# A change to a kernel

A Trainium2 kernel in raw Bass. Each change is traced through the code before it is run; then its result is given, and at the end why.

## The inputs

The reference program's inputs, by name, type and shape:

~~~text
x: float32 [64, 512, 512]
ctx_1024: float32 [64, 77, 512]
L0_xattn_Wq: float32 [512, 16, 32]
L0_xattn_Wk: float32 [512, 4, 32]
L0_xattn_Wv: float32 [512, 4, 32]
L0_xattn_Wo: float32 [32, 512]
L0_ffn_weight: float32 [512, 512]
L0_ffn_bias: float32 [512]
~~~

## The kernel

This version passes the check below. Parts that the changes do not touch are left out, as marked.

~~~python
from contextlib import ExitStack
import numpy as np
import concourse.bass as bass
from concourse import mybir
B, S, E = 64, 512, 512
CTX = 77
HEADS, GROUPS, D = 4, 4, 32
HD = HEADS * D
P = 128
EC = E // P
TPB = S // P
NP_ = B * TPB // 2
NT = B * TPB
SC = HEADS * CTX
VC = D + 2
HALF = P // 2
CHUNKS = 3
CR = -(-SC // CHUNKS)
STARTS = [min(c * CR, SC - P) for c in range(CHUNKS)]
CROWS = B * CTX
CT = CROWS // P
CLAST = CROWS - CT * P
XS = 4
UN = 2 * XS
GRP = NP_ // UN
SLOTS = 16
KEPT = SLOTS
RING = SLOTS // XS
ZEROED = 9
BR = 9
KFIRST = 8
CRING = 12
ORING = 8
WC = 2 * HD + HEADS
WQ_SUM, WQ_MEAN, WQ_CENTRE = 9, 14, 16
FW_SUM, FW_MEAN, FW_CUT, FW_TERN = 13, 19, 21, 22
BIAS_ROWS = 17
FW_T = FW_TERN + 4
KV_AHEAD = (14, 20)
X_AHEAD = (28, 32, 35, 38)
PROJ, ROPE, SCORE, VALUE, HEAD, RESID, STAT, RSTD = range(8)
EPS = 1e-5
MAGIC = float(12582912 + 0x6600)
HALF_OFFSET = 1536.0
ROPE_BASE = 10000.0
def segments():
    out = []
    for c, start in enumerate(STARTS):
        for h in range(HEADS):
            lo, hi = max(c * CR, CTX * h), min(c * CR + CR, SC, CTX * (h + 1))
            if lo < hi:
                assert c <= h <= c + 1
                out.append((c, lo - start, hi - lo, h, lo - CTX * h))
    return out
def build(nc, x, ctx_in, wq, wk, wv, wo, fw, fb, ident_d, qcos_d, qsin_d, kcos_d, ksin_d, out):
    F32, F32R = mybir.dt.float32, mybir.dt.float32r
    F16, BF16 = mybir.dt.float16, mybir.dt.bfloat16
    ALU, ACT, AX = mybir.AluOpType, mybir.ActivationFunctionType, mybir.AxisListType
    SEGS = segments()
    K_DMAS, V_DMAS = HEADS, len(SEGS)
# ... lines 61 to 64 left out
    with stack:
        def sb(name, shape, dt=F32):
            return stack.enter_context(nc.sbuf_tensor(name, shape, dt))
        def sem(name):
            return stack.enter_context(nc.semaphore(name))
        k_scr = nc.dram_tensor("k_scr", (P, CROWS), F32, kind="Internal").ap()
        v_scr = nc.dram_tensor("v_scr", (CROWS, HEADS, VC), F32, kind="Internal").ap()
        x_sb = sb("x_sb", [P, XS, TPB, E])
        with nc.sbuf_tensor("wkv_parts", [P, 2, EC, WC], F32R) as wkv_r, \
                nc.sbuf_tensor("cT_parts", [P, 2, 2, EC, P], F32R) as cT_parts:
            pass
        PARTS = 2 * EC * WC + 2 * 2 * EC * P
        x1_sb = sb("x1_sb", [P, SLOTS * TPB * E])
        xT_sb = sb("xT_sb", [P, 2, EC, P])
        q_sb = sb("q_sb", [P, 2 * HD])
        qa_sb = sb("qa_sb", [P, 2 * HD])
        qb_sb = sb("qb_sb", [P, 2 * HD])
        qr_sb = sb("qr_sb", [P, 2, 2 * HD])
        qT_sb = sb("qT_sb", [P, 2 * P])
        e_sb = sb("e_sb", [P, 2, 2, SC])
        pT_sb = sb("pT_sb", [P, 2, CHUNKS * P])
        pv_sb = sb("pv_sb", [P, 2, HEADS, VC])
        pw_sb = sb("pw_sb", [P, 2, HEADS, D + 1])
        pw2_sb = sb("pw2_sb", [P, 2, 2, D + 1])
        o_sb = sb("o_sb", [P, 2, HALF])
        oT_sb = sb("oT_sb", [P, P])
        sq_sb = sb("sq_sb", [P, E], BF16)
        k_blk = sb("k_blk", [P, 2, SC])
        v_blk = sb("v_blk", [P, 2, CHUNKS, HEADS, VC])
        bn_sb = sb("bn_sb", [P, 2, 6])
        mv_sb = sb("mv_sb", [P, UN, 2, 2])
# ... lines 96 to 111 left out
        qsin = sb("qsin", [P, TPB, D])
        wqs = sb("wqs", [P, EC, HD])
        wst = sb("wst", [P, E])
        wbar = sb("wbar", [P, D])
# ... lines 116 to 120 left out
        at = [PARTS]
        def early(*shape):
            n = int(np.prod(shape))
            v = x1_sb[:, at[0]:at[0] + n]
            at[0] += n
            names = "abcd"[:len(shape)]
            return v.rearrange(f"p ({' '.join(names)}) -> p {' '.join(names)}",
                               **{k: s for k, s in zip(names, shape)})
        wq_m = early(HD)
        wq_sb = early(EC, HEADS, GROUPS, D)
        wkv = early(EC, 2, HD)
        kcos = early(CT + 1, D)
        ksin = early(CT + 1, D)
        ctx_sb = early(CRING, E)
        wv_raw = wkv[:, :, 1, :].rearrange("p c (h d) -> p c h d", h=HEADS)
        cT_r = [cT_parts[:, m, :, :, :] for m in range(2)]
        ks_sb = early(2, HD)
        ka_sb = early(2, HD)
        kb_sb = early(2, HD)
        kr_sb = early(2, HD)
        kT_sb = early(ORING, P)
        v_sb = early(ORING, HEADS, VC)
        wvw = early(EC, HEADS, D)
        wvb = early(EC, HEADS)
# ... lines 145 to 152 left out
        fsum4 = early(EC)
        w16 = early(EC, E // 2).bitcast(F16)
        assert at[0] <= SLOTS * TPB * E
        qm_sb = x_sb[:, 3, :, :].rearrange("p (a b) e -> p a b e", a=2)
        q16T_sb = x_sb[:, 0, :, :].bitcast(F16).rearrange("p a (t c r) -> p (a t) c r", t=2, c=EC)
        u_sb = x_sb[:, 1, :, :]
        st_a = x_sb[:, 2, 0, 0:NT]
        xT_ps, y_ps, sc_ps, pT_ps = (
            stack.enter_context(nc.psum_tensor(n, [P, 2, 512], F32)) for n in ("xT_ps", "y_ps", "sc_ps", "pT_ps"))
        bank = [ps[:, n, :] for ps in (xT_ps, y_ps, sc_ps, pT_ps) for n in range(2)]
        def rows_of(ps, at0, n):
            return ps[:, :, at0:at0 + n * HALF].rearrange("p h (c r) -> p c h r", c=n)
        def scores_of(t):
            return sc_ps[:, :, t * SC // 2:(t + 1) * SC // 2].rearrange("p n (h a) -> p n h a", a=CTX)
        ident_in, ktable_in, krest_in, qtable_in = (
            sem(n) for n in ("ident_in", "ktable_in", "krest_in", "qtable_in"))
        wq_in, wkv_in, wo_in, wo_rest_in, fw_in, fb_in = (
            sem(n) for n in ("wq_in", "wkv_in", "wo_in", "wo_rest_in", "fw_in", "fb_in"))
        c_in = [sem(f"c_in{n}") for n in range(CRING)]
        k_out = [sem(f"k_out{n}") for n in range(ORING)]
        v_out = [sem(f"v_out{n}") for n in range(ORING)]
        x_in = [sem(f"x_in{n}") for n in range(UN)]
        k_in = [sem(f"k_in{n}") for n in range(2)]
        v_in = [sem(f"v_in{n}") for n in range(2)]
        x1_out = [sem(f"x1_out{n}") for n in range(XS)]
        x1_in = [sem(f"x1_in{n}") for n in range(XS)]
        y_out = [sem(f"y_out{n}") for n in range(XS)]
        zeroed = sem("zeroed")
        prep = sem("prep")
        wo_ready, fsum_ready, fsum_done, f_tern = (
            sem(n) for n in ("wo_ready", "fsum_ready", "fsum_done", "f_tern"))
        fT_done, fT_copied = sem("fT_done"), sem("fT_copied")
        cT_done, cT_copied, kv_done, kr_ready, v_copied, kT_done, kT_copied = (
            sem(n) for n in ("cT_done", "cT_copied", "kv_done", "kr_ready", "v_copied",
                             "kT_done", "kT_copied"))
        k_copied, k_mul = sem("k_copied"), sem("k_mul")
        whi_ready, wlo_ready, wvb_ready, clo_ready = (
            sem(n) for n in ("whi_ready", "wlo_ready", "wvb_ready", "clo_ready"))
        stats_ready, rs_ready = sem("stats_ready"), sem("rs_ready")
        xT_done, xT_copied_t, q_done, q_copied = (
            sem(n) for n in ("xT_done", "xT_copied_t", "q_done", "q_copied"))
        rope_mul, qr_ready, qT_done, qT_copied = (
            sem(n) for n in ("rope_mul", "qr_ready", "qT_done", "qT_copied"))
        sc_done, mx_ready, sub_done_t, exp_done_t = (
            sem(n) for n in ("sc_done", "mx_ready", "sub_done_t", "exp_done_t"))
        pT_done, pT_copied_t, pv_done, pv_copied = (
            sem(n) for n in ("pT_done", "pT_copied_t", "pv_done", "pv_copied"))
        rinv_ready, o_part, o_ready, wq_mean, wq_centred = (
            sem(n) for n in ("rinv_ready", "o_part", "o_ready", "wq_mean", "wq_centred"))
        wq_summed = sem("wq_summed")
        oT_done, oT_copied, y_done, added_t, sq_done, amax_done = (
            sem(n) for n in ("oT_done", "oT_copied", "y_done", "added_t", "sq_done", "amax_done"))
        bn_step, mv_ready, mean_ready = sem("bn_step"), sem("mv_ready"), sem("mean_ready")
        mid, var_ready, rs2_ready, scale_T, scale_row, scale_B, scale_ready, bias_ready = (
            sem(n) for n in ("mid", "var_ready", "rs2_ready", "scale_T", "scale_row", "scale_B",
                             "scale_ready", "bias_ready"))
        quant_01, quant_23, qT2_done, qT2_copied, ffn_done_t, scaled_t, sum_done_t = (
            sem(n) for n in ("quant_01", "quant_23", "qT2_done", "qT2_copied", "ffn_done_t", "scaled_t", "sum_done_t"))
        def at_least(eng, s, n):
            if isinstance(n, int) and n <= 0:
                return
            eng.wait_ge(s, n)
        def steps(eng, step):
            for k in range(UN):
                step(k, k, 0)
            with eng.Fori(1, GRP) as g:
                for k in range(UN):
                    step(g * UN + k, k, g)
            for k in range(RSTD):
                step(NP_ + k, k, GRP)
        def stage(i, k, g, lag):
            if isinstance(i, int) and not 0 <= i - lag < NP_:
                return None
            return i - lag, (k - lag) % UN, g + (k - lag) // UN
        def x1_at(kj, gj, t=None):
            off = (gj % RING) * (UN * 2 * E) + kj * 2 * E
            if t is None:
                return x1_sb[:, bass.ds(off, 2 * E)]
            return x1_sb[:, bass.ds(off + t * E, E)]
        def x1_turn(g, k):
            return ((g + (B - KEPT) // XS) % RING) * (XS * TPB * E) + k * TPB * E
        def stat_of(a, j, t, back):
            return a[:, bass.ds((j - SLOTS if back else j + B - KEPT) * TPB + t, 1)]
        def wv_cols(part):
            return wkv_r[:, part, :, HD:WC].rearrange("p c (h d) -> p c h d", h=HEADS)
        def wv_part(part):
            return wv_cols(part)[:, :, :, 0:D]
        def wv_mean(part):
            return wv_cols(part)[:, :, :, D]
        block = stack.enter_context(nc.Block())
        @block.sync
        def _(sp):
            for n in range(CRING):
                sp.dma_start(ctx_sb[:, n, :], ctx_rows[P * n:P * n + P, :]).then_inc(c_in[n], 16)
                if n == 0:
                    sp.dma_start(ident[:, :], ident_d).then_inc(ident_in, 16)
                    sp.dma_start(wkv[:, :, 0, :], wk.rearrange("(c p) n -> p c n", p=P)).then_inc(wkv_in, 16)
                    sp.dma_start(wkv[:, :, 1, :], wv.rearrange("(c p) n -> p c n", p=P)).then_inc(wkv_in, 16)
                elif n == 1:
                    sp.dma_start(kcos[:, 0:KFIRST, :], kcos_d[:, 0:KFIRST, :]).then_inc(ktable_in, 16)
                    sp.dma_start(ksin[:, 0:KFIRST, :], ksin_d[:, 0:KFIRST, :]).then_inc(ktable_in, 16)
                elif n == 3:
                    sp.dma_start(wo4[HALF:HALF + D, :], wo).then_inc(wo_rest_in, 16)
                elif n == 5:
                    sp.dma_start(kcos[:, KFIRST:CT + 1, :], kcos_d[:, KFIRST:CT + 1, :]).then_inc(krest_in, 16)
                    sp.dma_start(ksin[:, KFIRST:CT + 1, :], ksin_d[:, KFIRST:CT + 1, :]).then_inc(krest_in, 16)
            def x_load(b):
                for n in range(2):
                    sp.dma_start(x_sb[:, b, 2 * n:2 * n + 2, :], xv[b, :, 2 * n:2 * n + 2, :])\
                      .then_inc(x_in[2 * b + n], 16)
            def k_step(b, k):
                for h in range(HEADS):
                    sp.dma_start(k_blk[D * h:D * h + D, k % 2, CTX * h:CTX * h + CTX],
                                 k_scr[D * h:D * h + D, bass.ds(b * CTX, CTX)]).then_inc(k_in[k % 2], 16)
            def v_step(b, k, segs):
                for c, r, n, h, a in segs:
                    sp.dma_start(v_blk[r:r + n, k % 2, c, h, :], v_scr[bass.ds(b * CTX + a, n), h, :])\
                      .then_inc(v_in[k % 2], 16)
            def k_fetch(b, k):
                at_least(sp, sc_done, 2 * (b - 2) + 2)
                k_step(b, k)
            def v_fetch(b, k):
                at_least(sp, pv_done, 2 * (b - 2) + 2)
                v_step(b, k, SEGS)
            sp.wait_ge(zeroed, ZEROED)
# ... lines 278 to 319 left out
            def batch_step(b, k, g, store=True):
                for n in range(2):
                    at_least(sp, added_t, 4 * (b - XS) + 2 * n + 2)
                    sp.dma_start(x_sb[:, k, 2 * n:2 * n + 2, :].rearrange("p t e -> p (t e)"),
                                 xv[bass.ds(b, 1), :, 2 * n:2 * n + 2, :].rearrange("b p t e -> p (b t e)"))\
                      .then_inc(x_in[2 * k + n], 16)
                if store:
                    store_x1(b - XS, k, g - 1)
            def store_x1(b, k, g):
                sp.dma_start(ov[bass.ds(b, 1)].rearrange("b p t e -> p (b t e)"),
                             x1_sb[:, bass.ds((g % RING) * (XS * TPB * E) + k * TPB * E, TPB * E)])\
                  .then_inc(x1_out[k], 16)
# ... lines 332 to 344 left out
            def result_out(g, k, b):
                sp.wait_ge(sum_done_t, (g * XS + k) * TPB + TPB)
                sp.dma_start(ov[bass.ds(b, 1)].rearrange("b p t e -> p (b t e)"),
                             x1_sb[:, bass.ds(x1_turn(g, k), TPB * E)]).then_inc(y_out[k], 16)
            def x1_back(g, k):
                sp.wait_ge(y_out[k], (g - RING) * 16 + 16)
                sp.dma_start(x1_sb[:, bass.ds(x1_turn(g, k), TPB * E)],
                             ov[bass.ds(g * XS + k - SLOTS, 1)].rearrange("b p t e -> p (b t e)"))\
                  .then_inc(x1_in[k], 16)
            for k in range(XS):
                sp.wait_ge(x1_out[k], 16 * RING + 16 * ((B - KEPT) // XS))
            LAG = 2
# ... lines 357 to 374 left out
        def _(pool):
            pool.memset(ones_sb[:, :], 1.0).then_inc(zeroed, 1)
            pool.memset(v_sb[:, :, :, D + 1:D + 2], 1.0).then_inc(zeroed, 1)
            pool.memset(k_blk[:, :, :], 0.0).then_inc(zeroed, 1)
            pool.memset(v_blk[:, :, :, :, :], 0.0).then_inc(zeroed, 1)
            pool.memset(mhalf[:, :], -0.5).then_inc(zeroed, 1)
            pool.memset(bones[:, :], 0.0).then_inc(zeroed, 1)
# ... lines 382 to 385 left out
            def swapped(ap):
                return ap.rearrange("p (a b) -> p a b", b=2)[:, :, ::-1]
            def ctx_step(j, n, rows=P):
                pool.wait_ge(k_copied, j + 1)
# ... lines 390 to 406 left out
            def step(i, k, g):
                proj, rope, score, value, head, resid, stat, rstd = (stage(i, k, g, lag) for lag in range(RSTD + 1))
                if rope:
                    j, kj, gj = rope
                    at_least(pool, qr_ready, j)
                    pool.wait_ge(q_copied, j + 1)
                    half = slice(2 * (kj % 2), 2 * (kj % 2) + 2)
                    for table, dst in ((qcos, qa_sb), (qsin, qb_sb)):
                        pool.tensor_tensor(dst[:, :].rearrange("p (t h d) -> p t h d", t=2, h=HEADS),
                                           q_sb[:, :].rearrange("p (t h d) -> p t h d", t=2, h=HEADS),
                                           table[:, half, :].unsqueeze(2).broadcast_to([P, 2, HEADS, D]),
                                           ALU.mult).then_inc(rope_mul, 1)
# ... lines 419 to 430 left out
                if head:
                    j, kj, gj = head
                    pool.wait_ge(rinv_ready, j + 1)
                    pool.tensor_tensor(pw_sb[:, :, :, :].rearrange("p t h d -> p (t h) d"),
                                       pv_sb[:, :, :, 0:D + 1].rearrange("p t h d -> p (t h) d"),
                                       rinv_sb[:, :, :].rearrange("p t h -> p (t h)").unsqueeze(2)
                                       .broadcast_to([P, 2 * HEADS, D + 1]), ALU.mult).then_inc(o_part, 1)
# ... lines 438 to 455 left out
        @block.scalar
        def _(act):
            act.dma_start(wo4[0:D, :], wo).then_inc(wo_in, 16)
            act.wait_ge(wkv_in, 32)
            act.activation(wkv_r[:, 0, :, 0:HD], wkv[:, :, 0, :], ACT.Copy).then_inc(whi_ready, 1)
            act.activation(wv_part(0), wv_raw, ACT.Copy).then_inc(whi_ready, 1)
            def ctx_step(j, m, rows=P):
                act.wait_ge(cT_done, j + 1)
                at_least(act, kv_done, j - 1)
                act.activation(cT_r[m][:, 0, :, 0:rows],
                               bank[m][:, :].rearrange("p (c r) -> p c r", c=EC)[:, :, 0:rows],
                               ACT.Copy).then_inc(cT_copied, 1)
            def ctx_late(j, rows=P):
                m, n = j % 2, j % ORING
                act.wait_ge(kv_done, j + 1)
                at_least(act, k_mul, 2 * (j - 1))
                act.activation(ks_sb[0:rows, m, :], bank[2 + m][0:rows, 0:HD], ACT.Copy).then_inc(k_copied, 1)
                at_least(act, v_out[n], 16 * (j // ORING))
                act.activation(v_sb[0:rows, n, :, 0:D + 1],
                               bank[2 + m][0:rows, HD:WC].rearrange("p (h d) -> p h d", h=HEADS),
                               ACT.Copy).then_inc(v_copied, 1)
            def keys_out(j, rows=P):
                m, n = j % 2, j % ORING
                act.wait_ge(kT_done, j + 1)
                at_least(act, k_out[n], 16 * (j // ORING))
                act.activation(kT_sb[:, n, 0:rows], bank[4 + m][:, 0:rows], ACT.Copy).then_inc(kT_copied, 1)
            ctx_step(0, 0)
            for j in range(CT + 3):
                if j + 1 <= CT:
                    ctx_step(j + 1, (j + 1) % 2, P if j + 1 < CT else CLAST)
                if j <= CT:
                    ctx_late(j, P if j < CT else CLAST)
                if 0 <= j - 2 < CT:
                    keys_out(j - 2)
                o = (j - FW_T) // 3
                if (j - FW_T) % 3 == 0 and 0 <= o < EC:
                    act.wait_ge(fT_done, o + 1)
                    act.activation(wT[:, :, o * P:(o + 1) * P],
                                   bank[6 + o % 2][:, 0:E // 2].bitcast(F16).rearrange("p (c r) -> p c r", c=EC),
                                   ACT.Copy).then_inc(fT_copied, 1)
            def step(i, k, g):
                proj, rope, score, value, head, resid, stat, rstd = (stage(i, k, g, lag) for lag in range(RSTD + 1))
                def square(t):
                    j, kj, gj = stat
                    act.wait_ge(added_t, 2 * j + t + 1)
                    at_least(act, sq_done, 2 * j + t)
                    act.activation(sq_sb[:, :], x1_at(kj, gj, t), ACT.Square,
                                   accum_out=ssq[:, bass.ds(2 * j + t, 1)]).then_inc(sq_done, 1)
                if head:
                    j, kj, gj = head
                    act.wait_ge(pv_done, j + 1)
                    at_least(act, o_part, 2 * j)
                    act.activation(pv_sb[:, :, :, :].rearrange("p t h d -> p (t h d)"),
                                   bank[6][:, 0:2 * HEADS * VC], ACT.Copy).then_inc(pv_copied, 1)
                if score:
                    j, kj, gj = score
                    act.wait_ge(qT_done, j + 1)
                    if resid:
                        act.wait_ge(oT_done, resid[0] + 1)
                    at_least(act, sc_done, j)
                    act.activation(qT_sb[:, :].rearrange("p (c h r) -> p c h r", c=2, h=2), rows_of(sc_ps, SC, 2),
                                   ACT.Copy).then_inc(qT_copied, 1)
                if resid:
                    j, kj, gj = resid
                    act.wait_ge(oT_done, j + 1)
                    at_least(act, y_done, j)
                    act.activation(oT_sb[:, :].rearrange("p (c h r) -> p c h r", c=1, h=2), rows_of(sc_ps, SC + P, 1),
                                   ACT.Copy).then_inc(oT_copied, 1)
                if proj:
                    j, kj, gj = proj
                    act.wait_ge(xT_done, j + 1)
                    at_least(act, q_done, j)
                    for t in range(2):
                        act.activation(xT_sb[:, t, :, :].rearrange("p c (h r) -> p c h r", h=2),
                                       rows_of(xT_ps, t * E // 2, EC), ACT.Copy).then_inc(xT_copied_t, 1)
                    if isinstance(j, int) and j == 0:
                        keys_out(CT, CLAST)
                if value:
                    j, kj, gj = value
                    act.wait_ge(pT_done, j + 1)
                    at_least(act, pv_done, j)
                    for t in range(2):
                        act.activation(pT_sb[:, t, :].rearrange("p (c h r) -> p c h r", c=CHUNKS, h=2),
                                       rows_of(pT_ps, t * CHUNKS * HALF, CHUNKS), ACT.Copy).then_inc(pT_copied_t, 1)
                if stat:
                    square(0)
                if proj:
                    j, kj, gj = proj
                    act.wait_ge(q_done, j + 1)
                    at_least(act, rope_mul, 2 * j)
                    act.activation(q_sb[:, :], bank[0][:, 0:2 * HD], ACT.Copy).then_inc(q_copied, 1)
                if score:
                    j, kj, gj = score
                    act.wait_ge(rs_ready, j + 1)
                    for t in range(2):
                        act.wait_ge(sub_done_t, 2 * j + t + 1)
                        act.activation(e_sb[:, kj % 2, t, :], e_sb[:, kj % 2, t, :], ACT.Exp,
                                       scale=rs_sb[:, kj, t:t + 1]).then_inc(exp_done_t, 1)
                if stat:
                    square(1)
            steps(act, step)
            act.wait_ge(scale_ready, 1)
            act.wait_ge(mean_ready, NP_)
            def quantise(g, k, back):
                j = g * XS + k
                if back:
                    act.wait_ge(x1_in[k], (g - RING) * 16 + 16)
                at_least(act, qT2_done, 2 * j - 1)
                for t in range(2):
                    act.activation(qm_sb[:, 0, t, :], x1_sb[:, bass.ds(x1_turn(g, k) + t * E, E)], ACT.Copy,
                                   bias=MAGIC, scale=stat_of(rs2, j, t, back)).then_inc(quant_01, 1)
            def scale_out(g, k, back):
                j = g * XS + k
                for t in range(TPB):
                    act.wait_ge(ffn_done_t, 4 * j + t + 1)
                    at_least(act, sum_done_t, 4 * j + t - 3)
                    act.activation(u_sb[:, t, :], bank[4 + t][:, :], ACT.Identity,
                                   bias=stat_of(mean1, j, t, back), scale=cols[:, 6:7]).then_inc(scaled_t, 1)
            quantise(0, 0, False)
            for j in range(SLOTS):
                quantise((j + 1) // XS, (j + 1) % XS, j + 1 >= SLOTS)
                scale_out(j // XS, j % XS, False)
            with act.Fori(RING, B // XS - 1) as g:
                for k in range(XS):
                    quantise(g + (k + 1) // XS, (k + 1) % XS, True)
                    scale_out(g, k, True)
            for j in range(B - XS, B):
                if j + 1 < B:
                    quantise((j + 1) // XS, (j + 1) % XS, True)
                scale_out(j // XS, j % XS, True)
        @block.vector
        def _(dve):
            done = [0]
            def then(ins):
                done[0] += 1
                ins.then_inc(prep, 1)
                dve.wait_ge(prep, done[0])
            def low_ctx(j, m, rows=P):
                dve.wait_ge(cT_copied, j + 1)
                dve.tensor_tensor(cT_r[m][:, 1, :, 0:rows],
                                  bank[m][:, :].rearrange("p (c r) -> p c r", c=EC)[:, :, 0:rows],
                                  cT_r[m][:, 0, :, 0:rows].bitcast(F32), ALU.subtract).then_inc(clo_ready, 1)
            dve.wait_ge(wo_in, 16)
# ... lines 599 to 602 left out
            dve.wait_ge(fsum_done, 1)
            then(dve.tensor_copy(wbar[:, :], bank[6][:, 0:D]))
            dve.wait_ge(wkv_in, 32)
            then(dve.tensor_tensor(wvw, wv_raw, wbar[:, :].unsqueeze(1).unsqueeze(1).broadcast_to([P, EC, HEADS, D]),
# ... lines 607 to 610 left out
            dve.wait_ge(whi_ready, 2)
            dve.tensor_tensor(wkv_r[:, 1, :, 0:HD], wkv[:, :, 0, :], wkv_r[:, 0, :, 0:HD].bitcast(F32),
                              ALU.subtract).then_inc(wlo_ready, 1)
            dve.tensor_tensor(wv_part(1), wv_raw, wv_part(0).bitcast(F32), ALU.subtract).then_inc(wlo_ready, 1)
# ... lines 615 to 618 left out
            for t in range(2):
                rows = slice(t * HALF, t * HALF + D)
                if t == 1:
                    then(dve.tensor_reduce(wo_m[rows, :], wo4[rows, :], AX.X, ALU.add))
# ... lines 623 to 625 left out
            wq_groups = [wq_sb[:, :, :, g, :].rearrange("p c h d -> p (c h) d") for g in range(GROUPS)]
            wq_sum = wqs[:, :, :].rearrange("p c (h d) -> p (c h) d", h=HEADS)
            for j in range(CT + 3):
                if 1 <= j < CT:
# ... lines 630 to 644 left out
                if j == WQ_CENTRE:
                    dve.wait_ge(wq_mean, 1)
                    then(dve.tensor_scalar(wq_m[:, :], bank[6][:, 0:HD], 1.0 / E, None, ALU.mult))
                    dve.tensor_tensor(wqs[:, :, :], wqs[:, :, :], wq_m[:, :].unsqueeze(1).broadcast_to([P, EC, HD]),
                                      ALU.subtract).then_inc(wq_centred, 1)
                if j == BIAS_ROWS:
# ... lines 651 to 668 left out
                if j == FW_CUT:
                    dve.wait_ge(fsum_done, 2)
                    then(dve.tensor_scalar(cols[:, 1:2], bank[6][:, HD:HD + 1], 1.0 / (E * E), None, ALU.mult))
                    dve.tensor_scalar(cols[:, 2:3], cols[:, 1:2], 0.5, None, ALU.mult).then_inc(prep, 1)
                    done[0] += 1
# ... lines 674 to 683 left out
            def step(i, k, g):
                proj, rope, score, value, head, resid, stat, rstd = (stage(i, k, g, lag) for lag in range(RSTD + 1))
                if head:
                    j, kj, gj = head
                    dve.wait_ge(pv_copied, j + 1)
                    dve.reciprocal(rinv_sb[:, :, :], pv_sb[:, :, :, D + 1]).then_inc(rinv_ready, 1)
                if score:
                    j, kj, gj = score
# ... lines 692 to 711 left out
                if rope:
                    j, kj, gj = rope
                    for t in range(2):
                        dve.bn_aggr(mv_sb[:, kj, t, :], bn_sb[:, t, :]).then_inc(mv_ready, 1)
                if proj:
                    j, kj, gj = proj
                    dve.wait_ge(x_in[kj], gj * 16 + 16)
                    at_least(dve, mv_ready, 2 * j)
# ... lines 720 to 735 left out
                if rope:
                    j, kj, gj = rope
                    dve.wait_ge(mv_ready, 2 * j + 2)
                    dve.tensor_scalar(ve_sb[:, kj % 4, :], mv_sb[:, kj, :, 1], float(D), D * EPS, ALU.mult, ALU.add)\
                       .then_inc(stats_ready, 1)
                if proj:
                    j, kj, gj = proj
                    dve.bn_stats(bn_sb[:, 1, :], x_sb[:, kj // 2, 2 * (kj % 2) + 1, :]).then_inc(bn_step, 1)
            steps(dve, step)
            done[0] = 0
            def mids(ins):
                done[0] += 1
                ins.then_inc(mid, 1)
                dve.wait_ge(mid, done[0])
# ... lines 750 to 753 left out
            dve.wait_ge(scale_row, 1)
            dve.tensor_reduce(row_sb[0:1, 0:1], bank[0][0:1, 0:P], AX.X, ALU.max).then_inc(scale_B, 1)
            dve.wait_ge(scale_row, 2)
            mids(dve.tensor_scalar(cols[:, 4:5], bank[1][:, 0:1], 1.0 / 127.0, None, ALU.mult))
            dve.tensor_tensor(cols[:, 6:7], cols[:, 1:2], cols[:, 4:5], ALU.mult).then_inc(mid, 1)
            done[0] += 1
# ... lines 760 to 776 left out
            def unoffset(j, m):
                dve.wait_ge(qT2_done, 2 * j + m + 1)
                at_least(dve, ffn_done_t, 4 * j + 2 * m - 2)
                dve.tensor_scalar(q16T_sb[:, 2 * m:2 * m + 2, :, :],
                                  bank[m][:, :].bitcast(F16).rearrange("p (t c r) -> p t c r", t=2, c=EC),
                                  -HALF_OFFSET, None, ALU.add).then_inc(qT2_copied, 1)
            def add(g, k, t):
                dve.wait_ge(scaled_t, (g * XS + k) * TPB + t + 1)
                x1_tile = x1_sb[:, bass.ds(x1_turn(g, k) + t * E, E)]
                dve.tensor_tensor(x1_tile, x1_tile, u_sb[:, t, :], ALU.add).then_inc(sum_done_t, 1)
            def quantise(g, k, back):
                j = g * XS + k
                if back:
                    dve.wait_ge(x1_in[k], (g - RING) * 16 + 16)
                at_least(dve, qT2_done, 2 * j)
                for t in range(2):
                    dve.tensor_scalar(qm_sb[:, 1, t, :], x1_sb[:, bass.ds(x1_turn(g, k) + (2 + t) * E, E)],
                                      stat_of(rs2, j, 2 + t, back), MAGIC, ALU.mult, ALU.add).then_inc(quant_23, 1)
            def turn(g, k, back):
                j = g * XS + k
                left = B - j if isinstance(j, int) else B
                for m in range(2):
                    if left > 1:
                        unoffset(j + 1, m)
                    if m == 1 and left > 2:
                        quantise(g + (k + 2) // XS, (k + 2) % XS, back)
                    for t in range(2):
                        add(g, k, 2 * m + t)
# ... lines 805 to 816 left out
        def _(pe):
            pe.wait_ge(ident_in, 16)
            def ctx_T(j, rows=P):
                n = j % CRING
                pe.wait_ge(c_in[n], j // CRING * 16 + 16)
                at_least(pe, clo_ready, j - 1)
                for c in range(EC):
                    last = pe.transpose(bank[j % 2][:, c * P:c * P + rows],
                                        ctx_sb[0:rows, n, c * P:(c + 1) * P], ident[0:rows, 0:rows])
                last.then_inc(cT_done, 1)
            def ctx_kv(j, n, rows=P):
                m = n % 2
                at_least(pe, v_copied, j - 1)
                pe.wait_ge(clo_ready, j + 1)
                for n, (a, b) in enumerate(((0, 1), (1, 0), (0, 0))):
                    for c in range(EC):
                        last = pe.matmul(bank[2 + m][0:rows, 0:WC], cT_r[m][:, a, c, 0:rows], wkv_r[:, b, c, :],
                                         start=n == 0 and c == 0, stop=n == 2 and c == EC - 1)
                last.then_inc(kv_done, 1)
            def ctx_kT(j, n, rows=P):
                m = n % 2
                pe.wait_ge(kr_ready, j + 1)
                at_least(pe, kT_copied, j - 1)
                pe.transpose(bank[4 + m][:, 0:rows], kr_sb[0:rows, m, :], ident[0:rows, 0:rows])\
                  .then_inc(kT_done, 1)
            ctx_T(0)
            pe.wait_ge(zeroed, ZEROED)
            pe.wait_ge(wo_ready, 1)
            pe.matmul(bank[6][:, 0:D], ones_sb[0:D, :], wo_t[0:D, 0:D], start=True, stop=True).then_inc(fsum_done, 1)
            ctx_T(1)
            pe.wait_ge(whi_ready, 2)
            pe.wait_ge(wlo_ready, 2)
            pe.wait_ge(wvb_ready, 1)
            for j in range(CT + 3):
# ... lines 851 to 856 left out
                if j == WQ_MEAN:
                    pe.wait_ge(wq_summed, 1)
                    for c in range(EC):
                        last = pe.matmul(bank[6][:, 0:HD], ones_sb[:, :], wqs[:, c, :], start=c == 0, stop=c == EC - 1)
                    last.then_inc(wq_mean, 1)
                elif j == FW_MEAN:
                    pe.wait_ge(fsum_ready, 1)
                    pe.matmul(bank[6][:, HD:HD + 1], ones_sb[:, :], cols[:, 0:1], start=True, stop=True)\
                      .then_inc(fsum_done, 1)
                o = (j - FW_T) // 3
                if (j - FW_T) % 3 == 0 and 0 <= o < EC:
                    pe.wait_ge(f_tern, o + 1)
                    if o >= 2:
                        pe.wait_ge(fT_copied, o - 1)
                    for c in range(EC):
                        last = pe.transpose(bank[6 + o % 2][:, c * P // 2:(c + 1) * P // 2].bitcast(F16),
                                            w16[:, o, c * P:(c + 1) * P], ident16[:, :])
                    last.then_inc(fT_done, 1)
            pe.wait_ge(wq_centred, 1)
            pe.wait_ge(clo_ready, CT + 1)
# ... lines 877 to 882 left out
            def held(done_by, n, count, more):
                if isinstance(n, int):
                    pe.wait_ge(done_by, n)
                else:
                    pe.wait_ge(done_by, count)
                    pe.reg_add(count, count, more)
            def halves(ps, at0, src):
                for n in range(2):
                    lo, hi = n * HALF, (n + 1) * HALF
                    last = pe.transpose(ps[0:src.shape[1], n, at0:at0 + HALF], src[lo:hi, :], ident[lo:hi, lo:hi])
                return last
            def step(i, k, g):
                proj, rope, score, value, head, resid, stat, rstd = (stage(i, k, g, lag) for lag in range(RSTD + 1))
                if proj:
                    pe.wait_ge(x_in[proj[1]], proj[2] * 16 + 16)
                if score or resid:
                    at_least(pe, sub_done_t, 2 * (min(i - SCORE, NP_) if isinstance(i, int) else i - SCORE))
                if score:
                    j, kj, gj = score
                    held(qr_ready, j + 1, qr_count, 1)
                    for t in range(2):
                        last = halves(sc_ps, SC + t * HALF, qr_sb[:, kj % 2, t * HD:(t + 1) * HD])
                    last.then_inc(qT_done, 1)
                if resid:
                    j, kj, gj = resid
                    held(o_ready, j + 1, o_count, 1)
                    halves(sc_ps, SC + P, o_sb[:, :, :].rearrange("p t d -> p (t d)")).then_inc(oT_done, 1)
                if proj:
                    j, kj, gj = proj
                    if not isinstance(j, int) or j > 0:
                        held(q_copied, j, q_count, 1)
                    for t in range(2):
                        for c in range(EC):
                            last = halves(xT_ps, (t * EC + c) * HALF,
                                          x_sb[:, kj // 2, 2 * (kj % 2) + t, c * P:(c + 1) * P])
                    last.then_inc(xT_done, 1)
                    if isinstance(j, int) and j == 0:
                        ctx_kT(CT, CT % 4, CLAST)
                if value:
                    j, kj, gj = value
                    at_least(pe, pv_copied, j)
                    held(exp_done_t, 2 * j + 2, exp_count, 2)
                    for t in range(2):
                        for c, start in enumerate(STARTS):
                            last = halves(pT_ps, (t * CHUNKS + c) * HALF, e_sb[:, kj % 2, t, start:start + P])
                    last.then_inc(pT_done, 1)
                if score:
                    j, kj, gj = score
                    slot = kj // 2 % 2
                    if kj % 2 == 0:
                        pe.wait_ge(k_in[slot], gj * (2 * K_DMAS * 16) + (kj // 4 + 1) * (K_DMAS * 16))
                    if resid:
                        pe.wait_ge(oT_copied, resid[0] + 1)
                    pe.wait_ge(qT_copied, j + 1)
                    for t in range(2):
                        for n in range(2):
                            lo, hi, w = n * HALF, (n + 1) * HALF, SC // 2
                            last = pe.matmul(sc_ps[:, n, t * w:(t + 1) * w], qT_sb[lo:hi, t * P:(t + 1) * P],
                                             k_blk[lo:hi, slot, n * w:(n + 1) * w], start=True, stop=True)
                    last.then_inc(sc_done, 1)
                if resid:
                    j, kj, gj = resid
                    at_least(pe, added_t, 2 * j)
                    pe.wait_ge(oT_copied, j + 1)
                    for t in range(2):
                        rows = slice(t * HALF, (t + 1) * HALF)
                        last = pe.matmul(y_ps[:, t, :], oT_sb[rows, :], wst[rows, :], start=True, stop=True)
                    last.then_inc(y_done, 1)
                if proj:
                    j, kj, gj = proj
                    pe.wait_ge(xT_copied_t, 2 * j + 2)
                    for t in range(2):
                        for c in range(EC):
                            last = pe.matmul(bank[0][:, t * HD:(t + 1) * HD], xT_sb[:, t, c, :], wqs[:, c, :],
                                             start=c == 0, stop=c == EC - 1)
                    last.then_inc(q_done, 1)
                if value:
                    j, kj, gj = value
                    slot = kj // 2 % 2
                    if kj % 2 == 0:
                        pe.wait_ge(v_in[slot], gj * (2 * V_DMAS * 16) + (kj // 4 + 1) * (V_DMAS * 16))
                    pe.wait_ge(pT_copied_t, 2 * j + 2)
                    for t in range(2):
                        for c in (0, 2, 1):
                            at0 = (t * HEADS + c) * VC
                            last = pe.matmul(bank[6][:, at0:at0 + 2 * VC], pT_sb[:, t, c * P:(c + 1) * P],
                                             v_blk[:, slot, c, c:c + 2, :].rearrange("p h d -> p (h d)"),
                                             start=c == 0, stop=c == 1)
                    last.then_inc(pv_done, 1)
            steps(pe, step)
            pe.wait_ge(scale_T, 1)
            pe.matmul(bank[0][0:1, 0:P], cols[:, 2:3], ident[:, :], start=True, stop=True).then_inc(scale_row, 1)
            pe.wait_ge(scale_B, 1)
            pe.matmul(bank[1][:, 0:1], ones_sb[0:1, :], row_sb[0:1, 0:1], start=True, stop=True)\
              .then_inc(scale_row, 1)
            def q_T(j, m):
                pe.wait_ge(quant_23 if m else quant_01, 2 * j + 2)
                at_least(pe, qT2_copied, 2 * j + m - 1)
                for t in range(2):
                    for c in range(EC):
                        q16 = qm_sb[:, m, t, c * P:(c + 1) * P].bitcast(F16)
                        at0 = (t * E + c * P) // 2
                        last = pe.transpose(bank[m][:, at0:at0 + P // 2].bitcast(F16), q16[:, ::2], ident16[:, :])
                last.then_inc(qT2_done, 1)
            def ffn(j, t):
                pe.wait_ge(qT2_copied, 2 * j + t // 2 + 1)
                at_least(pe, scaled_t, 4 * j + t - 3)
                pe.matmul(bank[4 + t][:, :], bones[:, :], brow[:, :], start=True, stop=False)
                for c in range(EC):
                    last = pe.matmul(bank[4 + t][:, :], q16T_sb[:, t, c, :], wT[:, c, :], start=False,
                                     stop=c == EC - 1)
                last.then_inc(ffn_done_t, 1)
            q_T(0, 0)
            q_T(0, 1)
            pe.wait_ge(bias_ready, 1)
            def batch(j, more=True):
                for m in range(2):
                    for t in range(2):
                        ffn(j, 2 * m + t)
                    if more:
                        q_T(j + 1, m)
            batch(0)
            with pe.Fori(1, B - 1) as j:
                batch(j)
            batch(B - 1, False)
def kernel(**inputs):
    import concourse.bacc as bacc
    from concourse.bass_utils import run_bass_kernel_spmd
    nc = bacc.Bacc("TRN2", target_bir_lowering=False, num_devices=1)
    f = np.float32
    inv = (f(1.0) / f(ROPE_BASE) ** (np.arange(0, D, 2, dtype=f) / f(D))).astype(f)
    def tables(pos):
        ang = pos.astype(f)[..., None] * inv
        c, s = np.cos(ang), np.sin(ang)
        return (np.ascontiguousarray(np.repeat(c, 2, axis=-1), f),
                np.ascontiguousarray(np.stack([s, -s], axis=-1).reshape(*pos.shape, D), f))
    qcos, qsin = tables(np.arange(S).reshape(P, TPB))
    kcos, ksin = tables(np.arange((CT + 1) * P).reshape(CT + 1, P).T % CTX)
    arrays = {
        "in_x": np.asarray(inputs["x"]),
        "in_ctx": np.asarray(inputs["ctx_1024"]),
        "in_wq": np.asarray(inputs["L0_xattn_Wq"]).reshape(E, HEADS, GROUPS, D),
        "in_wk": np.asarray(inputs["L0_xattn_Wk"]).reshape(E, HD),
        "in_wv": np.asarray(inputs["L0_xattn_Wv"]).reshape(E, HD),
        "in_wo": np.asarray(inputs["L0_xattn_Wo"]),
        "in_fw": np.asarray(inputs["L0_ffn_weight"]),
# ... lines 1029 to 1035 left out
    aps = [nc.dram_tensor(n, a.shape, mybir.dt.from_np(a.dtype), kind="ExternalInput").ap()
           for n, a in arrays.items()]
    out = nc.dram_tensor("out_y", (B, S, E), mybir.dt.float32, kind="ExternalOutput").ap()
    build(nc, *aps, out)
    got = run_bass_kernel_spmd(nc, [arrays], core_ids=[0])
    return got.results[0]["out_y"]
~~~

## The check

Each version is built for the chip and then run in the instruction-level simulator with its race detector on. The run must end, and the outputs must be finite and agree with the reference within bounds. A version can fail by a data race, a semaphore race, a deadlock, NaN or inf, wrong values, a read of memory that it has not written, or a refusal by the build. The simulator fills memory that was never written with NaN and refuses most reads of bytes that still belong to an earlier tile.

## Change 1, to the kernel above

~~~diff
--- before.py
+++ after.py
@@ -202,6 +202,7 @@
         wq_summed = sem("wq_summed")
         oT_done, oT_copied, y_done, added_t, sq_done, amax_done = (
             sem(n) for n in ("oT_done", "oT_copied", "y_done", "added_t", "sq_done", "amax_done"))
+        q_half, pv_half = sem("q_half"), sem("pv_half")
         bn_step, mv_ready, mean_ready = sem("bn_step"), sem("mv_ready"), sem("mean_ready")
         mid, var_ready, rs2_ready, scale_T, scale_row, scale_B, scale_ready, bias_ready = (
             sem(n) for n in ("mid", "var_ready", "rs2_ready", "scale_T", "scale_row", "scale_B",
@@ -505,8 +506,8 @@
                     j, kj, gj = head
                     act.wait_ge(pv_done, j + 1)
                     at_least(act, o_part, 2 * j)
-                    act.activation(pv_sb[:, :, :, :].rearrange("p t h d -> p (t h d)"),
-                                   bank[6][:, 0:2 * HEADS * VC], ACT.Copy).then_inc(pv_copied, 1)
+                    act.activation(pv_sb[:, :, :, :].rearrange("p t h d -> p t (h d)"),
+                                   pT_ps[:, :, 0:HEADS * VC], ACT.Copy).then_inc(pv_copied, 1)
                 if score:
                     j, kj, gj = score
                     act.wait_ge(qT_done, j + 1)
@@ -543,7 +544,8 @@
                     j, kj, gj = proj
                     act.wait_ge(q_done, j + 1)
                     at_least(act, rope_mul, 2 * j)
-                    act.activation(q_sb[:, :], bank[0][:, 0:2 * HD], ACT.Copy).then_inc(q_copied, 1)
+                    act.activation(q_sb[:, :].rearrange("p (t n) -> p t n", t=2), xT_ps[:, :, 0:HD], ACT.Copy)\
+                       .then_inc(q_copied, 1)
                 if score:
                     j, kj, gj = score
                     act.wait_ge(rs_ready, j + 1)
@@ -948,27 +950,41 @@
                         rows = slice(t * HALF, (t + 1) * HALF)
                         last = pe.matmul(y_ps[:, t, :], oT_sb[rows, :], wst[rows, :], start=True, stop=True)
                     last.then_inc(y_done, 1)
+                def project(second):
+                    for c in range(EC):
+                        for n in range(2):
+                            rows, t = slice(n * HALF, (n + 1) * HALF), n ^ second
+                            last = pe.matmul(xT_ps[:, t, 0:HD], xT_sb[rows, t, c, :], wqs[rows, c, :],
+                                             start=second == 0 and c == 0, stop=second == 1 and c == EC - 1)
+                            if second == 0 and c == EC - 1:
+                                last.then_inc(q_half, 1)
+                    return last
+                def values(second, slot):
+                    for c in (0, 2, 1):
+                        for n in range(2):
+                            rows, t = slice(n * HALF, (n + 1) * HALF), n ^ second
+                            last = pe.matmul(pT_ps[:, t, c * VC:(c + 2) * VC], pT_sb[rows, t, c * P:(c + 1) * P],
+                                             v_blk[rows, slot, c, c:c + 2, :].rearrange("p h d -> p (h d)"),
+                                             start=second == 0 and c == 0, stop=second == 1 and c == 1)
+                            if second == 0 and c == 1:
+                                last.then_inc(pv_half, 1)
+                    return last
                 if proj:
-                    j, kj, gj = proj
-                    pe.wait_ge(xT_copied_t, 2 * j + 2)
-                    for t in range(2):
-                        for c in range(EC):
-                            last = pe.matmul(bank[0][:, t * HD:(t + 1) * HD], xT_sb[:, t, c, :], wqs[:, c, :],
-                                             start=c == 0, stop=c == EC - 1)
-                    last.then_inc(q_done, 1)
+                    pe.wait_ge(xT_copied_t, 2 * proj[0] + 2)
+                    project(0)
                 if value:
                     j, kj, gj = value
                     slot = kj // 2 % 2
                     if kj % 2 == 0:
                         pe.wait_ge(v_in[slot], gj * (2 * V_DMAS * 16) + (kj // 4 + 1) * (V_DMAS * 16))
                     pe.wait_ge(pT_copied_t, 2 * j + 2)
-                    for t in range(2):
-                        for c in (0, 2, 1):
-                            at0 = (t * HEADS + c) * VC
-                            last = pe.matmul(bank[6][:, at0:at0 + 2 * VC], pT_sb[:, t, c * P:(c + 1) * P],
-                                             v_blk[:, slot, c, c:c + 2, :].rearrange("p h d -> p (h d)"),
-                                             start=c == 0, stop=c == 1)
-                    last.then_inc(pv_done, 1)
+                    values(0, slot)
+                if proj:
+                    pe.wait_ge(q_half, 2 * proj[0] + 2)
+                    project(1).then_inc(q_done, 1)
+                if value:
+                    pe.wait_ge(pv_half, 2 * value[0] + 2)
+                    values(1, slot).then_inc(pv_done, 1)
             steps(pe, step)
             pe.wait_ge(scale_T, 1)
             pe.matmul(bank[0][0:1, 0:P], cols[:, 2:3], ident[:, :], start=True, stop=True).then_inc(scale_row, 1)
~~~

### Trace

Step 1. The diff, hunk by hunk.
- Semaphore hunk: two new semaphores, `q_half` and `pv_half`.
- Scalar `head`: the copy into `pv_sb` reads `pT_ps[:, :, 0:HEADS * VC]` (banks 6 and 7, columns 0:136) instead of `bank[6][:, 0:272]`.
- Scalar `proj`: the copy into `q_sb` reads `xT_ps[:, :, 0:HD]` (banks 0 and 1, columns 0:128) instead of `bank[0][:, 0:256]`.
- Tensor queue: the query projection and the value product become `project(second)` and `values(second, slot)`. Contraction is split into partitions 0:64 and 64:128. The order becomes `project(0)`, `values(0)`, `project(1)`, `values(1)`, and `q_done` and `pv_done` move to the second halves.

Step 2. Semaphores first. The printed lists hold about 62 array semaphores (12 + 8 + 8 + 8 + 2 + 2 + 4 + 4 + 4 for `c_in` to `y_out`, plus the named input ones) and fewer than 90 others. Two more stay under the 256 on the core, of which some are reserved. Who increments `q_half`? Only `project(0)`, at `c == EC - 1`, once for n=0 and once for n=1, so 2 per pair. The wait is `2 * proj[0] + 2`: pair 0 needs 2, pair 60 needs 122, pair 127 needs 256. `pv_half` is raised at c == 1, the last of `(0, 2, 1)`, for both n, again 2 per pair. Each target is the total of all increments issued so far, so no subset of them can meet it.

Step 3. Is the product whole? With second=0, t = n: bank 0 takes rows 0:64 of t=0, and bank 1 takes rows 64:128 of t=1. With second=1, t = 1-n: bank 1 takes rows 0:64 of t=1, and bank 0 takes rows 64:128 of t=0. Each bank receives both halves for c = 0..3, eight matmuls in all. The values follow the same pattern with `pT_sb[rows, t, ...]` and `v_blk[rows, slot, c, ...]`, which take the same partitions on both operands. Both sums are complete.

Step 4. Flags. For bank 0, the first matmul (n=0, c=0, second=0) has `start=True` and the other seven have False; bank 1 is alike through n=1. For bank 6: c=0 starts and clears the bank's bits, writing columns 0:68. Then c=2 writes 68:136, where the bits are clear, so it overwrites. Then c=1 adds onto 34:102. In `values(1)` every column 0:136 has its bit set, so c=0, 2 and 1 all add. No second start falls in either bank, so nothing clears a partial sum. The leftover transposes in columns up to 512 (banks 0, 1) or 384 (6, 7) are overwritten where they are read. `stop` comes on the last matmul for both t.

Step 5. Can two row tiles write one bank at once? The Trainium skill's PSUM page states that TensorE writes from different row tiles of one tiling mode to one bank × quadrant collide, and that software must order them. In `project(0)` row tile 0 goes to bank 0 and row tile 1 to bank 1, so they are disjoint. `project(1)` swaps them: row tile 0 into bank 1, where row tile 1 wrote. Between them stands `pe.wait_ge(q_half, 2 * proj[0] + 2)`, raised on the matmuls themselves, hence on completion. Earlier matmuls of each tile complete no later, since matmuls complete in program order. `values` swaps behind `pv_half` likewise, and `values(0)` uses banks 6 and 7, apart from 0 and 1.

The next transposes are a second crossing: `halves(xT_ps, ...)` puts row tile 0 into bank 0, last written by row tile 1. They stand behind `held(q_copied, j, q_count, 1)`, and that copy waited on `q_done`. `q_done` is on n=1, c=3, the last instruction of `project(1)`; n=0's matmul precedes it in program order. `halves(pT_ps, ...)` stands behind `at_least(pe, pv_copied, j)`. Both crossings are ordered.

Step 6. Do the new sums overwrite transposes not yet copied? `project(0)` now writes bank 1 too. The xT copies read both banks through `rows_of(xT_ps, ...)`, and `pe.wait_ge(xT_copied_t, 2 * proj[0] + 2)` covers both t. `pe.wait_ge(pT_copied_t, 2 * j + 2)` covers both copies out of banks 6 and 7. Scalar's copy of q spans banks 0 and 1 while the tensor queue is held off them by `q_copied`. The pv copy for pair i-4 runs in step i; the transposes of pair i-3 wait for `pv_copied` ≥ i-3, which counts pair i-4. Some vector lines of `step` are left out; both banks were already written by the tensor engine every step.

Step 7. Are the sources held long enough? `xT_sb` is rewritten after `at_least(act, q_done, j)`, `pT_sb` after `at_least(act, pv_done, j)`, and `v_blk` after `at_least(sp, pv_done, 2 * (b - 2) + 2)`. All three counts now rise after the second half, so no half reads replaced data. `v_in` is still waited for before `values(0)`.

Step 8. Deadlock: `q_done` of step i now comes after the waits for `v_in` and `pT_copied_t`. Scalar's printed order is the pv copy, qT, oT, xT, the pT copies, `square(0)`, then `act.wait_ge(q_done, j + 1)`, so the pT copies precede the wait. `square(0)` needs `added_t` of the stat pair, i-6, whose residual step was i-1. The pT copies need `pT_done`, sent earlier in the step; its exps came from scalar's step i-1.

What does `v_in` need? Batch b is used at step 2b+3. Its slot is freed by `pv_done` of pair 2b-3, step 2b. An x load ahead of it on the SP queue waits on a residual. For batch b+4 that is pair 2b+1, step 2b+6, while v of batch b+3 is needed at 2b+9. Had an x load needed a later step, the former order would have stalled at the same wait. The SP loop is partly left out, but the only new dependence is q of the same step, and the rope consumer (lag 1) needs it one step later.

Step 9. Ends. At i=0 only proj exists: `project(0)`, wait 2, `project(1)`. At i=3 value pair 0 joins with `slot` = 0 and target 2. In the tail (i=128..130) proj is None, `values` alone runs, and the last target is 256. `slot` is bound in the first value branch of the same step before `values(1, slot)`. In the loop the targets are the same expressions as the waits for `xT_copied_t` and `pT_copied_t`.

Step 10. Legality. K=64 at starts 0 and 64 with 128 output columns is the form already used for scores and for `y_ps`. Outputs of 128 and 68 fp32 stay in a bank. Scalar's inputs are `[P, 2, 136]` and `[P, 2, 128]`, stepping along the partition over two PSUM banks; the output views match in shape, and t stays outermost, so readers of `q_sb` and `pv_sb` see the old layout.

Step 11. After the loop, bank 0 is written behind `scale_T` and bank 1 behind `scale_B`, both downstream of all attention work, and `ffn` writes 6 and 7 behind `bias_ready`. Part of that chain is not printed, but it depends on every pair's result.

Step 12. Weighing. No step ended in a fault. The riskiest access is `project(1)` and `values(1)` accumulating into a bank that the other row tile has just written; `pe.wait_ge(q_half, 2 * proj[0] + 2)` and its `pv_half` twin close it. The remaining doubt lies in unprinted queue order. The forecast is that the version passes.

Verdict before the run: it passes the check (chance of passing: 88 in 100).

### Result

The version passed the check. It also gave the right result on a Trainium2 chip.

## Why change 1 passed

A near version failed with a data race:

~~~text
PsumBankConflict: PSUM bank conflict (core 0): PE WRITE(xT_ps) and the earlier PE WRITE(xT_ps) both use PSUM bank 1, partitions 0-31, and nothing orders them: the earlier instruction is PE instruction #709 and engine PE is only synchronized with PE instructions through #700. PSUM collision: two Tensor Engine matmuls from different row tiles (stationary operands at SBUF partitions 64 and 0, tiling mode 64x128) write the same PSUM bank quadrant (partitions 0-127 and 0-127) without ordering. The PE array runs different row tiles of one tiling mode concurrently; on trn2 this is NRT error 1004 (PSUM_COLLISION) at 4 or more fp32 columns per matmul and silently wrong sums at 1-2 columns.
[cut]
~~~

From that version to this one:

~~~diff
--- before.py
+++ after.py
@@ -203,4 +203,5 @@
         oT_done, oT_copied, y_done, added_t, sq_done, amax_done = (
             sem(n) for n in ("oT_done", "oT_copied", "y_done", "added_t", "sq_done", "amax_done"))
+        q_half, pv_half = sem("q_half"), sem("pv_half")
         bn_step, mv_ready, mean_ready = sem("bn_step"), sem("mv_ready"), sem("mean_ready")
         mid, var_ready, rs2_ready, scale_T, scale_row, scale_B, scale_ready, bias_ready = (
@@ -956,4 +957,6 @@
                             last = pe.matmul(xT_ps[:, t, 0:HD], xT_sb[rows, t, c, :], wqs[rows, c, :],
                                              start=second == 0 and c == 0, stop=second == 1 and c == EC - 1)
+                            if second == 0 and c == EC - 1:
+                                last.then_inc(q_half, 1)
                     return last
                 def values(second, slot):
@@ -964,4 +967,6 @@
                                              v_blk[rows, slot, c, c:c + 2, :].rearrange("p h d -> p (h d)"),
                                              start=second == 0 and c == 0, stop=second == 1 and c == 1)
+                            if second == 0 and c == 1:
+                                last.then_inc(pv_half, 1)
                     return last
                 if proj:
@@ -976,6 +981,8 @@
                     values(0, slot)
                 if proj:
+                    pe.wait_ge(q_half, 2 * proj[0] + 2)
                     project(1).then_inc(q_done, 1)
                 if value:
+                    pe.wait_ge(pv_half, 2 * value[0] + 2)
                     values(1, slot).then_inc(pv_done, 1)
             steps(pe, step)
~~~

The weakest place is where `project(1)` swaps banks. With `t = n ^ second`, `project(0)` puts partitions 64:128 into bank 1, and the first matmul of `project(1)` (n = 0) puts partitions 0:64 into that same bank.

The rule comes from the PSUM skill page and is repeated by the message: two TensorE matmuls from different row tiles of one tiling mode must not write one bank quadrant unordered. Queue order does not suffice, because row tiles run concurrently.

`pe.wait_ge(q_half, 2 * proj[0] + 2)` supplies the order. `last.then_inc(q_half, 1)` sits on the last matmul of each row tile, two per pair, so the wait needs both.

The near version lacked these lines. Its message names PE writes of `xT_ps` in bank 1, stationary operands at partitions 64 and 0, with the earlier write #709 and synchronization only through #700. That fits the last matmul of one row tile in `project(0)` against the first of `project(1)`; the exact source pair is likely, as the message does not print it.

The `pv_half` lines guard the same swap of banks 6 and 7 in `values`; no run shows a conflict there.

The trace in hindsight. The forecast was right. Step 5 decided it: it found the row-tile swap and closed it with the `q_half` and `pv_half` waits; it also closed the return to transposes through `q_copied` and `pv_copied`.

The count of step 2 holds: 12 + 8 + 8 + 8 + 2 + 2 + 4 + 4 + 4 is 52, and the ten named input semaphores make it 62. The others come to 71 with the two new ones, so the total of 133 fits.

Steps 6, 8 and 11 rested partly on left-out lines: the vector part of `step`, the SP loop and the chain to `scale_T` and `bias_ready`. The pass settles the doubt about queue order for the simulator, and the correct chip run found no harm.

To carry over. When a contraction is split into row tiles of one tiling mode that take turns on one PSUM bank, check that a wait that implies completion of the earlier tile's last matmul, or an explicit drain, stands before the other tile's first write, since program order on TensorE does not order them.
